# Cross-attention layer, two transformer decoder layers and an RWKV-style recurrent layer

A Trainium2 kernel in Tile, and a series of changes to it. Each change is traced through the code, then its result is given.

The 2048 tokens are kept in four SBUF tiles `xg`, one per group of 512 tokens, and the layers update them group by group in place, except that the last feed-forward part writes its result to the output. A first attention layer, two decoder layers with self-attention, cross-attention and an MLP, and a recurrent layer with its feed-forward part run one after another. In `attention`, keys and values are placed in zeroed ring tiles `kbd` and `vbd`, so that one matmul serves several heads; each `vbd` block carries two columns of ones, which makes the context matmul also deliver the softmax denominators. TensorE writes PSUM tiles of one or two banks, ScalarE and VectorE move results to SBUF, GpSimd does elementwise work on SBUF tiles, and DMAs load weights and rearrange layouts. Tile derives the semaphores from the accesses to each tile and gives slots to tiles by tag.

## The inputs

The reference program's inputs, by name, type and shape:

~~~text
x: float32 [32, 64, 256]
ctx_2048: float32 [32, 64, 256]
mask_1x1xSxS2_fc1: float32 [1, 1, 64, 64]
mask_Bx1xSxS2_ff1: float32 [32, 1, 64, 64]
L0_xattn_w_qk: float32 [64, 64]
L0_xattn_w_v: float32 [64, 64]
L0_xattn_b_v: float32 [64]
L0_xattn_w_t: float32 [64, 64]
L0_xattn_b_t: float32 [64]
L1_xattn_ln1_s: float32 [256]
L1_xattn_ln1_b: float32 [256]
L1_xattn_w_qkv: float32 [256, 768]
L1_xattn_b_qkv: float32 [768]
L1_xattn_w_ao: float32 [256, 256]
L1_xattn_b_ao: float32 [256]
L1_xattn_ln2_s: float32 [256]
L1_xattn_ln2_b: float32 [256]
L1_xattn_w_q: float32 [256, 256]
L1_xattn_b_q: float32 [256]
L1_xattn_w_kv: float32 [256, 512]
L1_xattn_b_kv: float32 [512]
L1_xattn_w_co: float32 [256, 256]
L1_xattn_b_co: float32 [256]
L1_xattn_ln3_s: float32 [256]
L1_xattn_ln3_b: float32 [256]
L1_xattn_w1: float32 [256, 1024]
L1_xattn_b1: float32 [1024]
L1_xattn_w2: float32 [1024, 256]
L1_xattn_b2: float32 [256]
L2_xattn_ln1_s: float32 [256]
L2_xattn_ln1_b: float32 [256]
L2_xattn_w_qkv: float32 [256, 768]
L2_xattn_b_qkv: float32 [768]
L2_xattn_w_ao: float32 [256, 256]
L2_xattn_b_ao: float32 [256]
L2_xattn_ln2_s: float32 [256]
L2_xattn_ln2_b: float32 [256]
L2_xattn_w_q: float32 [256, 256]
L2_xattn_b_q: float32 [256]
L2_xattn_w_kv: float32 [256, 512]
L2_xattn_b_kv: float32 [512]
L2_xattn_w_co: float32 [256, 256]
L2_xattn_b_co: float32 [256]
L2_xattn_ln3_s: float32 [256]
L2_xattn_ln3_b: float32 [256]
L2_xattn_w1: float32 [256, 1024]
L2_xattn_b1: float32 [1024]
L2_xattn_w2: float32 [1024, 256]
L2_xattn_b2: float32 [256]
L3_xattn_ln1_w: float32 [256]
L3_xattn_ln1_b: float32 [256]
L3_xattn_ln2_w: float32 [256]
L3_xattn_ln2_b: float32 [256]
L3_xattn_maa_x: float32 [256]
L3_xattn_maa_w1: float32 [256, 160]
L3_xattn_maa_w2: float32 [5, 32, 256]
L3_xattn_maa_stack: float32 [5, 256]
L3_xattn_time_decay: float32 [256]
L3_xattn_decay_w1: float32 [256, 64]
L3_xattn_decay_w2: float32 [64, 256]
L3_xattn_faaaa: float32 [32, 8]
L3_xattn_Wr: float32 [256, 256]
L3_xattn_Wk: float32 [256, 256]
L3_xattn_Wv: float32 [256, 256]
L3_xattn_Wg: float32 [256, 256]
L3_xattn_Wo: float32 [256, 256]
L3_xattn_gn_w: float32 [256]
L3_xattn_gn_b: float32 [256]
L3_xattn_ffn_maa_k: float32 [256]
L3_xattn_ffn_maa_r: float32 [256]
L3_xattn_ffn_Wk: float32 [256, 256]
L3_xattn_ffn_Wr: float32 [256, 256]
L3_xattn_ffn_Wv: float32 [256, 256]
~~~

## The kernel

This version passes the check below.

~~~python
from contextlib import ExitStack
import concourse.bass as bass
import concourse.tile as tile
from concourse import mybir
from concourse.masks import make_identity
from concourse._compat import with_exitstack
FP = mybir.dt.float32
AF = mybir.ActivationFunctionType
ALU = mybir.AluOpType
AX = mybir.AxisListType
B, S, E = 32, 64, 256
T = B * S
P = 128
NG = 4
NT = T // P // NG
GB = B // NG
GR = T // NG
NH, HD = 16, 16
FF = 4 * E
RH, RS = 32, 8
XM = 32
LN_EPS = 1e-5
_VEC_SIZES = [("L0_b_t", 1)]
for _l in ("L1", "L2"):
    _VEC_SIZES += [
        (f"{_l}_{n}", c)
        for n, c in [
            ("ln1_s", 2), ("ln1_b", 2), ("ln2_s", 2), ("ln2_b", 2), ("ln3_s", 2), ("ln3_b", 2),
            ("b_q1", 2), ("b_k1", 2), ("b_v1", 2), ("b_q2", 2), ("b_k2", 2), ("b_v2", 2), ("b1", 8),
        ]
    ]
_VEC_SIZES += [
    (f"L3_{n}", 2)
    for n in (
        "ln1_w", "ln1_b", "ln2_w", "ln2_b", "maa_x", "gn_w", "gn_b", "ffn_maa_k", "ffn_maa_r",
        "time_decay", "faaaa",
    )
] + [("L3_maa_stack", 10)]
VEC = {}
_at = 0
for _n, _c in _VEC_SIZES:
    VEC[_n] = _at
    _at += _c
NVEC = _at
ROWS = ["L1_b_ao", "L1_b_co", "L1_b2", "L2_b_ao", "L2_b_co", "L2_b2", "L0_b_v"]
ROW = {n: i for i, n in enumerate(ROWS)}
W3 = {n: i for i, n in enumerate(["Wk", "Wv", "Wr", "Wg", "Wo", "ffn_Wk", "ffn_Wr", "ffn_Wv"])}
@with_exitstack
def tile_xattn_stack(ctx: ExitStack, tc: tile.TileContext, a: dict, out: bass.AP):
    nc = tc.nc
    PSUM = bass.MemoryType.PSUM
    const = ctx.enter_context(tc.tile_pool(name="const", bufs=1))
    small = ctx.enter_context(tc.tile_pool(name="small", bufs=4))
    psum = ctx.enter_context(tc.tile_pool(name="psum", bufs=4, space=PSUM))
    dram = ctx.enter_context(tc.tile_pool(name="dram", bufs=2, space=bass.MemoryType.DRAM))
    def bank(name):
        return psum.tile([P, 512], FP, tag="mm", name=name)
    def two_banks(name):
        return psum.tile([P, 2, 512], FP, tag="sc", name=name, bufs=2)
    x_rows = a["x"].rearrange("(g j p) n -> g p j n", g=NG, p=P)
    y_rows = a["y"].rearrange("(g j p) n -> g p j n", g=NG, p=P)
    xg = [const.tile([P, NT, E], FP, name=f"x{g}") for g in range(NG)]
    bd = const.tile([P, 3, P], FP, name="bd")
    nc.vector.memset(bd, 0.0)
    for h in range(2):
        nc.scalar.dma_start(
            bd[h * S : (h + 1) * S, :, h * S : (h + 1) * S], a["l0w"].rearrange("w c o -> c w o")
        )
    for g in range(NG):
        nc.sync.dma_start(xg[g], x_rows[g])
    vecs = const.tile([P, NVEC], FP, name="vecs")
    nc.scalar.dma_start(vecs, a["vecs"])
    rows = const.tile([P, len(ROWS), E], FP, name="rows")
    nc.scalar.dma_start(rows, a["rows"].partition_broadcast(P))
    ident = const.tile([P, P], FP, name="ident")
    make_identity(nc, ident)
    half = const.tile([P, 8], FP, name="half")
    nc.vector.memset(half, -0.5)
    tiny = const.tile([P, 2], FP, name="tiny")
    nc.vector.memset(tiny[:, 0:1], 1e-7)
    nc.vector.memset(tiny[:, 1:2], LN_EPS)
    def vec(name, i=0):
        c = VEC[name] + i
        return vecs[:, c : c + 1]
    def row(name, n=None):
        r = rows[:, ROW[name], :]
        return r if n is None else r.unsqueeze(1).broadcast_to([P, n, E])
    qb = const.tile([P, 8], FP, name="qb")
    QB = {}
    for i, n in enumerate(("L1_b_q1", "L1_b_q2", "L2_b_q1", "L2_b_q2")):
        nc.vector.tensor_scalar(qb[:, 2 * i : 2 * i + 2], vecs[:, VEC[n] : VEC[n] + 2], 0.25, None, ALU.mult)
        QB[n] = 2 * i
    def layer0(g, pool, yg):
        for u in range(NT // 2):
            xq = pool.tile([P, 2, E], FP, tag="xq", name=f"xq_{g}_{u}")
            xk = pool.tile([P, 2, E], FP, tag="xk", name=f"xk_{g}_{u}")
            for dst, src in ((xq, yg), (xk, xg[g])):
                ps = bank(f"pqk_{g}_{u}")
                nc.tensor.matmul(ps, bd[:, 0, :], src[:, 2 * u : 2 * u + 2, :], start=True, stop=True)
                nc.scalar.copy(dst, ps.rearrange("p (j n) -> p j n", j=2))
            d = pool.tile([P, 2, E], FP, tag="d", name=f"d_{g}_{u}")
            for v in range(2):
                j = 2 * u + v
                ps = bank(f"pxv_{g}_{j}")
                for c in range(2):
                    nc.tensor.matmul(
                        ps[:, c * P : (c + 1) * P], xg[g][:, j, c * P : (c + 1) * P], bd[:, 1, :],
                        start=True, stop=True,
                    )
                xvT = pool.tile([P, 2, 2, S], FP, tag="xvT", name=f"xvT_{g}_{j}")
                nc.vector.tensor_tensor(
                    xvT.rearrange("p c h o -> p c (h o)"), ps[:, :E].rearrange("p (c o) -> p c o", c=2),
                    row("L0_b_v")[:, :P].unsqueeze(1).broadcast_to([P, 2, P]), ALU.add,
                )
                pe = two_banks(f"pe_{g}_{j}")
                for c in range(2):
                    for h in range(2):
                        hs = slice(h * S, (h + 1) * S)
                        nc.tensor.matmul(
                            pe[:, h, c * E : (c + 1) * E], xq[hs, v, c * P : (c + 1) * P], xk[hs, v, :],
                            start=True, stop=True,
                        )
                nmx = small.tile([P, 4], FP, tag="nmx", name=f"nmx_{g}_{j}")
                rs = small.tile([P, 4], FP, tag="rs", name=f"rs_{g}_{j}")
                att = pool.tile([P, 4, E], FP, tag="att", name=f"att_{g}_{j}")
                pe4 = pe.rearrange("p h (c m) -> p (h c) m", c=2)
                nc.vector.tensor_reduce(nmx, pe4, AX.X, ALU.max, negate=True)
                for i in range(4):
                    nc.scalar.activation(
                        att[:, i, :], pe4[:, i, :], AF.Exp, bias=nmx[:, i : i + 1], accum_out=rs[:, i : i + 1]
                    )
                ri = small.tile([P, 2, 2], FP, tag="ri", name=f"ri_{g}_{j}")
                nc.vector.reciprocal(ri.rearrange("p h c -> p (h c)"), rs)
                nc.gpsimd.tensor_tensor(
                    xvT, xvT, ri.rearrange("p h c -> p c h").unsqueeze(3).broadcast_to([P, 2, 2, S]), ALU.mult
                )
                pr = bank(f"pr_{g}_{j}")
                for c in range(2):
                    for h in range(2):
                        hs = slice(h * S, (h + 1) * S)
                        nc.tensor.matmul(
                            pr[hs, :E], xvT[:, c, h, :], att[:, 2 * h + c, :], start=(c == 0), stop=(c == 1)
                        )
                for c in range(2):
                    for h in range(2):
                        hs = slice(h * S, (h + 1) * S)
                        nc.tensor.matmul(
                            pr[hs, E:], ri[:, h, c : c + 1].broadcast_to([P, S]), att[:, 2 * h + c, :],
                            start=(c == 0), stop=(c == 1),
                        )
                den = pool.tile([P, E], FP, tag="den", name=f"den_{g}_{j}")
                nc.scalar.activation(den, pr[:, E:], AF.Identity, bias=tiny[:, 0:1])
                nc.vector.reciprocal(den, den)
                nc.vector.tensor_tensor(den, den, pr[:, :E], ALU.mult)
                nc.gpsimd.tensor_tensor(d[:, v, :], xg[g][:, j, :], den, ALU.subtract)
            ps = bank(f"pt_{g}_{u}")
            nc.tensor.matmul(ps, bd[:, 2, :], d, start=True, stop=True)
            r = pool.tile([P, 2, E], FP, tag="r", name=f"r_{g}_{u}")
            nc.scalar.activation(r, ps.rearrange("p (j n) -> p j n", j=2), AF.Relu, bias=vec("L0_b_t"))
            xs = xg[g][:, 2 * u : 2 * u + 2, :]
            nc.gpsimd.tensor_tensor(xs, xs, r, ALU.add)
    def layernorm_T(g, pool, scale, bias, dst, tag):
        stats = small.tile([P, NT, 6], FP, tag="stats", name=f"stats_{tag}")
        mv = small.tile([P, NT, 2], FP, tag="mv", name=f"mv_{tag}")
        for j in range(NT):
            nc.vector.bn_stats(stats[:, j, :], xg[g][:, j, :])
            nc.vector.bn_aggr(mv[:, j, :], stats[:, j, :])
        rstd = small.tile([P, NT], FP, tag="rstd", name=f"rstd_{tag}")
        nc.gpsimd.tensor_scalar(rstd, mv[:, :, 1], 1.0, LN_EPS, ALU.mult, ALU.add)
        nc.gpsimd.tensor_tensor(rstd, rstd, half[:, :NT], ALU.pow)
        xn = pool.tile([P, NT, E], FP, tag="xn", name=f"xn_{tag}", bufs=1)
        for j in range(NT):
            nc.vector.tensor_scalar(
                xn[:, j, :], xg[g][:, j, :], mv[:, j, 0:1], rstd[:, j : j + 1], ALU.subtract, ALU.mult
            )
        for c in range(2):
            ps = bank(f"pln_{tag}_{c}")
            for j in range(NT):
                nc.tensor.transpose(ps[:, j * P : (j + 1) * P], xn[:, j, c * P : (c + 1) * P], ident)
            d = dst(c)
            src = ps if len(d.shape) == 2 else ps.rearrange("p (b t) -> p b t", b=GB)
            nc.scalar.activation(d, src, AF.Identity, bias=vec(bias, c), scale=vec(scale, c))
    def project_T(ps, w, cols, src):
        for c in range(2):
            nc.tensor.matmul(ps, w[:, c, cols], src[:, c, :], start=(c == 0), stop=(c == 1))
    def project_rows(srcT, w, nk, done, tag):
        for u in range(NT // 2):
            ps = bank(f"prow_{tag}_{u}")
            for v in range(2):
                j = 2 * u + v
                for c in range(nk):
                    nc.tensor.matmul(
                        ps[:, v * E : (v + 1) * E], srcT[:, c, j * P : (j + 1) * P], w[:, c, :],
                        start=(c == 0), stop=(c == nk - 1),
                    )
            done(u, ps.rearrange("p (j n) -> p j n", j=2))
    def add_row(g, r):
        nc.gpsimd.tensor_tensor(xg[g], xg[g], r.unsqueeze(1).broadcast_to([P, NT, E]), ALU.add)
    def add_to_x(g):
        def done(u, ps):
            xs = xg[g][:, 2 * u : 2 * u + 2, :]
            nc.vector.tensor_tensor(xs, xs, ps, ALU.add)
        return done
    def attention(g, pool, qsrc, kvsrc, wq, wk, wv, wo, iqb, bk, mask, negm, kbds, vbds, tag):
        qT = pool.tile([P, 2, GR], FP, tag="qT", name=f"qT_{tag}")
        kT = pool.tile([P, 2, GR], FP, tag="kT", name=f"kT_{tag}")
        for o in range(2):
            cols = slice(o * P, (o + 1) * P)
            ps = bank(f"pk_{tag}_{o}")
            project_T(ps, wk, cols, kvsrc)
            nc.scalar.activation(kT[:, o, :], ps, AF.Identity, bias=vec(bk, o))
        kbd = kbds()
        for h in range(8):
            hs = slice(h * HD, (h + 1) * HD)
            nc.sync.dma_start(kbd[hs, :, h % 4, :], kT[hs, :, :])
        for o in range(2):
            cols = slice(o * P, (o + 1) * P)
            ps = bank(f"pq_{tag}_{o}")
            project_T(ps, wq, cols, qsrc)
            nc.scalar.activation(qT[:, o, :], ps, AF.Identity, bias=qb[:, iqb + o : iqb + o + 1], scale=0.25)
        vts = []
        for h4 in range(GB // 4):
            ps = bank(f"pv_{tag}_{h4}")
            for b in range(4):
                toks = slice((4 * h4 + b) * S, (4 * h4 + b + 1) * S)
                for hl in range(2):
                    for c in range(2):
                        nc.tensor.matmul(
                            ps[hl * S : (hl + 1) * S, b * P : (b + 1) * P],
                            kvsrc[:, c, toks], wv[:, c, hl * P : (hl + 1) * P],
                            start=(c == 0), stop=(c == 1),
                        )
            vt = vbds()
            for hl in range(2):
                hs = slice(hl * S, (hl + 1) * S)
                nc.scalar.copy(
                    vt[hs, :, :, hl * 17 : hl * 17 + HD],
                    ps[hs, :].rearrange("p (b n d) -> p b n d", b=4, n=8),
                )
            vts.append(vt)
        cT = pool.tile([P, 2, GR], FP, tag="cT", name=f"cT_{tag}")
        for j in range(NT):
            sc = two_banks(f"psc_{tag}_{j}")
            for c in range(2):
                for r in range(2):
                    rs_ = slice(r * S, (r + 1) * S)
                    for h in range(2):
                        toks = slice((2 * j + h) * S, (2 * j + h + 1) * S)
                        nc.tensor.matmul(
                            sc[h * S : (h + 1) * S, r, c * 256 : (c + 1) * 256].rearrange("p (i k) -> p i k", i=4),
                            qT[rs_, c, toks], kbd[rs_, c, :, toks], start=True, stop=True,
                        )
            s = pool.tile([P, NH, S], FP, tag="s", name=f"s_{tag}_{j}", bufs=3)
            nc.vector.tensor_tensor(
                s, sc.rearrange("p r (h k) -> p (r h) k", k=S),
                mask(j).unsqueeze(1).broadcast_to([P, NH, S]), ALU.mult,
            )
            nc.gpsimd.tensor_tensor(s, s, negm(j).unsqueeze(1).broadcast_to([P, NH, S]), ALU.add)
            mx = small.tile([P, NH], FP, tag="mx", name=f"mx_{tag}_{j}")
            nc.vector.tensor_reduce(mx, s, AX.X, ALU.max)
            for eng, hh in ((nc.vector, slice(0, 8)), (nc.gpsimd, slice(8, 16))):
                eng.tensor_tensor(
                    s[:, hh, :], s[:, hh, :], mx[:, hh].unsqueeze(2).broadcast_to([P, 8, S]), ALU.subtract
                )
            pT = pool.tile([P, 8, P], FP, tag="pT", name=f"pT_{tag}_{j}")
            for q in range(2):
                ps = bank(f"ppT_{tag}_{j}_{q}")
                for i in range(4):
                    k = 4 * q + i
                    nc.tensor.transpose(
                        ps[:, i * P : (i + 1) * P],
                        s[:, 2 * k : 2 * k + 2, :].rearrange("p h k -> p (h k)"), ident,
                    )
                nc.scalar.activation(
                    pT[:, 4 * q : 4 * q + 4, :].rearrange("p i k -> p (i k)"), ps, AF.Exp
                )
            pc = bank(f"pc_{tag}_{j}")
            for n in range(8):
                k = 4 * (n % 4 // 2) + 2 * (n // 4) + n % 2
                for h in range(2):
                    bl = 2 * j + h
                    nc.tensor.matmul(
                        pc[h * S : (h + 1) * S, n * 34 : (n + 1) * 34],
                        pT[:, k, h * S : (h + 1) * S], vts[bl // 4][:, bl % 4, n, :],
                        start=True, stop=True,
                    )
            pcv = pc[:, : 17 * NH].rearrange("p (h e) -> p h e", e=17)
            ri = small.tile([P, NH], FP, tag="ris", name=f"ris_{tag}_{j}")
            nc.vector.reciprocal(ri, pcv[:, :, 16])
            cn = pool.tile([P, NH, HD], FP, tag="cn", name=f"cn_{tag}_{j}")
            nc.vector.tensor_tensor(
                cn, pcv[:, :, :HD], ri.unsqueeze(2).broadcast_to([P, NH, HD]), ALU.mult
            )
            ps = bank(f"pcT_{tag}_{j}")
            for c in range(2):
                nc.tensor.transpose(
                    ps[:, c * P : (c + 1) * P],
                    cn[:, 8 * c : 8 * c + 8, :].rearrange("p h d -> p (h d)"), ident,
                )
            nc.scalar.copy(cT[:, :, j * P : (j + 1) * P], ps[:, :E].rearrange("p (c k) -> p c k", c=2))
        project_rows(cT, wo, 2, add_to_x(g), f"o_{tag}")
    def mlp(g, pool, lnT, w1, w2, b1, tag):
        hT = pool.tile([P, 8, GR], FP, tag="hT", name=f"hT_{tag}", bufs=1)
        for f in range(8):
            ps = bank(f"pf_{tag}_{f}")
            project_T(ps, w1, slice(f * P, (f + 1) * P), lnT)
            nc.scalar.activation(hT[:, f, :], ps, AF.Gelu_apprx_tanh, bias=vec(b1, f))
        project_rows(hT, w2, 8, add_to_x(g), f"f_{tag}")
    with tc.tile_pool(name="l0", bufs=2) as pool:
        for g in range(NG):
            yg = pool.tile([P, NT, E], FP, tag="y", name=f"y{g}")
            nc.sync.dma_start(yg, y_rows[g])
            layer0(g, pool, yg)
    with tc.tile_pool(name="lw", bufs=1) as wp, tc.tile_pool(name="lp", bufs=2) as pool:
        m1 = wp.tile([P, S], FP, name="m1")
        n1 = wp.tile([P, S], FP, name="n1")
        m2 = wp.tile([P, B // 2, S], FP, name="m2")
        n2 = wp.tile([P, B // 2, S], FP, name="n2")
        for h in range(2):
            nc.scalar.dma_start(m1[h * S : (h + 1) * S, :], a["m1"])
        nc.scalar.dma_start(m2, a["m2"].rearrange("(j p) k -> p j k", p=P))
        for m, n in ((m1, n1), (m2, n2)):
            nc.vector.tensor_scalar(n, m, 10000.0, -10000.0, ALU.mult, ALU.add)
        def ring(name, shape, n, fill=lambda t: None):
            tiles = []
            for i in range(n):
                t = wp.tile(shape, FP, name=f"{name}{i}")
                nc.gpsimd.memset(t, 0.0)
                fill(t)
                tiles.append(t)
            turn = [0]
            def take():
                turn[0] += 1
                return tiles[turn[0] % n]
            return take
        vbds = ring("vbd", [P, 4, 8, 34], 4, lambda t: [
            nc.gpsimd.memset(t[hl * S : (hl + 1) * S, :, :, hl * 17 + HD], 1.0) for hl in range(2)
        ])
        kbds = ring("kbd", [P, 2, 4, GR], 2)
        def weight(name, key, k, n, eng=nc.sync):
            w = wp.tile([P, k, n], FP, tag=name, name=f"{key}_t")
            eng.dma_start(w, a[key].rearrange("(c p) n -> p c n", p=P))
            return w
        def bias_row(name, key, bv, wo):
            r = wp.tile([P, E], FP, tag=f"br_{key}", name=name)
            ps = bank(f"p{name}")
            for c in range(2):
                nc.tensor.matmul(ps[:, :E], vec(bv, c).broadcast_to([P, P]), wo[:, c, :], start=(c == 0), stop=(c == 1))
            nc.vector.tensor_tensor(r, ps[:, :E], row(key), ALU.add)
            return r
        for li, L in enumerate(("L1", "L2")):
            wqk = weight("wqk", f"{L}_wqkv", 2, 3 * E)
            wao = weight("wao", f"{L}_w_ao", 2, E)
            wq2 = weight("wq2", f"{L}_w_q", 2, E)
            wkv = weight("wkv", f"{L}_w_kv", 2, 2 * E)
            wco = weight("wco", f"{L}_w_co", 2, E)
            w1 = weight("w1", f"{L}_w1", 2, FF)
            w2 = weight("w2", f"{L}_w2", 8, E)
            r1 = bias_row(f"r1_{L}", f"{L}_b_ao", f"{L}_b_v1", wao)
            r2 = bias_row(f"r2_{L}", f"{L}_b_co", f"{L}_b_v2", wco)
            for g in range(NG):
                t = f"{L}s{g}"
                lnT = pool.tile([P, 2, GR], FP, tag="lnT", name=f"lnT_{t}")
                layernorm_T(g, pool, f"{L}_ln1_s", f"{L}_ln1_b", lambda c: lnT[:, c, :], t)
                add_row(g, r1)
                attention(
                    g, pool, lnT, lnT, wqk[:, :, :E], wqk[:, :, E : 2 * E], wqk[:, :, 2 * E :], wao,
                    QB[f"{L}_b_q1"], f"{L}_b_k1", lambda j: m1, lambda j: n1, kbds, vbds, t,
                )
            for g in range(NG):
                t = f"{L}c{g}"
                ctxT = pool.tile([P, 2, GR], FP, tag="ctxT", name=f"ctxT_{t}")
                nc.sync.dma_start(ctxT, a["yT"].rearrange("(c p) t -> p c t", p=P)[:, :, g * GR : (g + 1) * GR])
                lnT = pool.tile([P, 2, GR], FP, tag="lnT", name=f"lnT_{t}")
                layernorm_T(g, pool, f"{L}_ln2_s", f"{L}_ln2_b", lambda c: lnT[:, c, :], t)
                add_row(g, r2)
                attention(
                    g, pool, lnT, ctxT, wq2, wkv[:, :, :E], wkv[:, :, E:], wco,
                    QB[f"{L}_b_q2"], f"{L}_b_k2",
                    lambda j: m2[:, g * NT + j, :], lambda j: n2[:, g * NT + j, :], kbds, vbds, t,
                )
            for g in range(NG):
                t = f"{L}m{g}"
                lnT = pool.tile([P, 2, GR], FP, tag="lnT", name=f"lnT_{t}")
                layernorm_T(g, pool, f"{L}_ln3_s", f"{L}_ln3_b", lambda c: lnT[:, c, :], t)
                add_row(g, row(f"{L}_b2"))
                mlp(g, pool, lnT, w1, w2, f"{L}_b1", t)
    w3p = ctx.enter_context(tc.tile_pool(name="w3", bufs=1))
    w3 = w3p.tile([P, 8, 2, E], FP, name="w3_t")
    for i in range(8):
        nc.sync.dma_start(w3[:, i], a["w3"][i].rearrange("(c p) n -> p c n", p=P))
    mw1 = w3p.tile([P, 2, 5 * XM], FP, name="mw1")
    nc.scalar.dma_start(mw1, a["maa_w1"].rearrange("(c p) n -> p c n", p=P))
    mw2a = w3p.tile([P, E], FP, name="mw2a")
    nc.scalar.dma_start(mw2a, a["maa_w2"][:P])
    mw2b = w3p.tile([XM, E], FP, name="mw2b")
    nc.scalar.dma_start(mw2b, a["maa_w2"][P:])
    dw1 = w3p.tile([P, 2, 64], FP, name="dw1")
    nc.scalar.dma_start(dw1, a["decay_w1"].rearrange("(c p) n -> p c n", p=P))
    dw2 = w3p.tile([64, E], FP, name="dw2")
    nc.scalar.dma_start(dw2, a["decay_w2"])
    st01 = w3p.tile([P, 2, B, 2], FP, name="st01")
    nc.scalar.dma_start(st01, a["st01"])
    s0 = w3p.tile([P, 2, RS, B], FP, name="s0")
    nc.scalar.dma_start(s0, a["s0"])
    sel = w3p.tile([P, 2, P], FP, name="sel")
    nc.scalar.dma_start(sel, a["sel"])
    selu = w3p.tile([P, 2, P], FP, name="selu")
    for c in range(2):
        nc.vector.tensor_scalar(selu[:, c], sel[:, c], vec("L3_faaaa", c), None, ALU.mult)
    avg = w3p.tile([P, P], FP, name="avg")
    nc.scalar.dma_start(avg, a["avg"])
    gnh = w3p.tile([P, 4], FP, name="gnh")
    nc.vector.tensor_scalar(gnh[:, 0:2], vecs[:, VEC["L3_gn_w"] : VEC["L3_gn_w"] + 2], 0.5, None, ALU.mult)
    nc.vector.tensor_scalar(gnh[:, 2:4], vecs[:, VEC["L3_gn_b"] : VEC["L3_gn_b"] + 2], 0.5, None, ALU.mult)
    out_rows = out.rearrange("(g j p) n -> g p j n", g=NG, p=P)
    def shifted(g, pool, ext, row_of_state, tag):
        nc.gpsimd.tensor_copy(ext[:, :, :, 0], st01[:, :, g * GB : (g + 1) * GB, row_of_state])
        sx = pool.tile([P, 2, GB, S], FP, tag="sx", name=f"sx_{tag}")
        for c in range(2):
            nc.gpsimd.tensor_tensor(sx[:, c], ext[:, c, :, :S], ext[:, c, :, 1:], ALU.subtract)
        return sx
    def by_batch(ap):
        return ap.rearrange("p (b t) -> p b t", b=GB)
    def mixed(dst, c, ext, sx, coef):
        nc.vector.scalar_tensor_tensor(by_batch(dst), sx[:, c], coef, ext[:, c, :, 1:], ALU.mult, ALU.add)
    def recurrent(g, pool):
        t = f"r{g}"
        ext = pool.tile([P, 2, GB, S + 1], FP, tag="ext", name=f"ext_{t}")
        layernorm_T(g, pool, "L3_ln1_w", "L3_ln1_b", lambda c: ext[:, c, :, 1:], t)
        sx = shifted(g, pool, ext, 1, t)
        xm = pool.tile([P, 2, GR], FP, tag="x5", name=f"xm_{t}", bufs=2)
        for c in range(2):
            mixed(xm[:, c, :], c, ext, sx, vec("L3_maa_x", c))
        ta = pool.tile([P, GR], FP, tag="ta", name=f"ta_{t}")
        tb4 = pool.tile([P, P], FP, tag="tb4", name=f"tb4_{t}")
        tb = pool.tile([XM, GR], FP, tag="tb", name=f"tb_{t}")
        ps = bank(f"pma_{t}")
        project_T(ps, mw1, slice(0, P), xm)
        nc.scalar.activation(ta, ps, AF.Tanh)
        ps = bank(f"pmb_{t}")
        for c in range(2):
            for q in range(4):
                nc.tensor.matmul(
                    ps[q * XM : (q + 1) * XM, :P], mw1[:, c, P:], xm[:, c, q * P : (q + 1) * P],
                    start=(c == 0), stop=(c == 1),
                )
        nc.scalar.activation(tb4, ps[:, :P], AF.Tanh)
        for q in range(4):
            nc.sync.dma_start(tb[:, q * P : (q + 1) * P], tb4[q * XM : (q + 1) * XM, :])
        def mix(m):
            x5 = pool.tile([P, 2, GR], FP, tag="x5", name=f"x5_{t}_{m}", bufs=2)
            for c in range(2):
                ps = bank(f"px5_{t}_{m}_{c}")
                cols = slice(c * P, (c + 1) * P)
                lw, rt = (mw2a, ta) if m < 4 else (mw2b, tb)
                part = slice((m % 4) * XM, (m % 4 + 1) * XM)
                nc.tensor.matmul(ps, lw[part, cols], rt[part, :], start=True, stop=True)
                d = by_batch(x5[:, c, :])
                nc.vector.scalar_tensor_tensor(
                    d, by_batch(ps), vec("L3_maa_stack", 2 * m + c), sx[:, c], ALU.add, ALU.mult
                )
                nc.gpsimd.tensor_tensor(d, d, ext[:, c, :, 1:], ALU.add)
            return x5
        def shift_in(dst, src, func=AF.Copy, **kw):
            nc.scalar.activation(dst[:, :, 1:], by_batch(src)[:, :, : S - 1], func, **kw)
        x5 = mix(2)
        vT = pool.tile([P, 2, GR], FP, tag="vT", name=f"vT_{t}")
        vsh = pool.tile([P, 2, GB, S], FP, tag="vsh", name=f"vsh_{t}")
        nc.gpsimd.memset(vsh[:, :, :, 0], 0.0)
        for o in range(2):
            ps = bank(f"pv_{t}_{o}")
            project_T(ps, w3[:, W3["Wv"]], slice(o * P, (o + 1) * P), x5)
            shift_in(vsh[:, o], ps)
            nc.scalar.copy(vT[:, o, :], ps)
        vd = dram.tile([2, P, GR], FP, tag="vd", name=f"vd_{t}")
        nc.sync.dma_start(vd.rearrange("c p t -> p c t"), vsh.rearrange("p c b t -> p c (b t)"))
        vb = []
        for c in range(2):
            v = pool.tile([P, RS, GR], FP, tag="vb", name=f"vb_{t}_{c}", bufs=2)
            src = vd.rearrange("e (i z h) t -> z h (e i) t", z=2, h=16)[c]
            for h in range(16):
                nc.sync.dma_start(
                    v[h * 8 : (h + 1) * 8], src[h].unsqueeze(0).broadcast_to([RS, RS, GR])
                )
            vb.append(v)
        x5 = mix(3)
        rT = pool.tile([P, 2, GR], FP, tag="rT", name=f"rT_{t}")
        for o in range(2):
            ps = bank(f"pr_{t}_{o}")
            project_T(ps, w3[:, W3["Wr"]], slice(o * P, (o + 1) * P), x5)
            nc.scalar.copy(rT[:, o, :], ps)
        x5 = mix(0)
        ksh = pool.tile([P, 2, GB, S], FP, tag="ksh", name=f"ksh_{t}")
        nc.gpsimd.memset(ksh[:, :, :, 0], 0.0)
        rk = pool.tile([P, 2, GR], FP, tag="rk", name=f"rk_{t}")
        for o in range(2):
            ps = bank(f"pk_{t}_{o}")
            project_T(ps, w3[:, W3["Wk"]], slice(o * P, (o + 1) * P), x5)
            shift_in(ksh[:, o], ps)
            nc.vector.tensor_tensor(rk[:, o, :], ps, rT[:, o, :], ALU.mult)
        x5 = mix(1)
        ps = bank(f"pdc_{t}")
        for c in range(2):
            for q in range(2):
                nc.tensor.matmul(
                    ps[q * 64 : (q + 1) * 64, :256], dw1[:, c, :], x5[:, c, q * 256 : (q + 1) * 256],
                    start=(c == 0), stop=(c == 1),
                )
        dT = pool.tile([64, GR], FP, tag="dT", name=f"dT_{t}")
        for q in range(2):
            nc.scalar.activation(dT[:, q * 256 : (q + 1) * 256], ps[q * 64 : (q + 1) * 64, :256], AF.Tanh)
        wsh = pool.tile([P, 2, GB, S], FP, tag="wsh", name=f"wsh_{t}")
        nc.gpsimd.memset(wsh[:, :, :, 0], 0.0)
        for c in range(2):
            ps = bank(f"pw_{t}_{c}")
            nc.tensor.matmul(ps, dw2[:, c * P : (c + 1) * P], dT, start=True, stop=True)
            nc.scalar.activation(ps, ps, AF.Exp, bias=vec("L3_time_decay", c))
            shift_in(wsh[:, c], ps, AF.Exp, scale=-1.0)
        x5 = mix(4)
        gt = pool.tile([P, 2, GR], FP, tag="gt", name=f"gt_{t}")
        for o in range(2):
            ps = bank(f"pg_{t}_{o}")
            project_T(ps, w3[:, W3["Wg"]], slice(o * P, (o + 1) * P), x5)
            nc.scalar.activation(gt[:, o, :], ps, AF.Tanh, scale=0.5)
            nc.vector.scalar_tensor_tensor(gt[:, o, :], gt[:, o, :], 1.0, ps, ALU.add, ALU.mult)
        pa = two_banks(f"pa_{t}")
        for c in range(2):
            v = vb[c]
            for e in range(2):
                ds = slice(4 * e, 4 * e + 4)
                eng = nc.gpsimd if e == 0 else nc.vector
                eng.tensor_tensor(
                    v[:, ds, :], v[:, ds, :],
                    ksh[:, c].rearrange("p b t -> p (b t)").unsqueeze(1).broadcast_to([P, 4, GR]), ALU.mult,
                )
            nc.gpsimd.tensor_copy(
                v.rearrange("p d (b t) -> p d b t", b=GB)[:, :, :, 0], s0[:, c, :, g * GB : (g + 1) * GB]
            )
            w_ = wsh[:, c].rearrange("p b t -> p (b t)")
            for d in range(RS):
                nc.vector.tensor_tensor_scan(v[:, d, :], w_, v[:, d, :], 0.0, ALU.mult, ALU.add)
            for e in range(2):
                ds = slice(4 * e, 4 * e + 4)
                eng = nc.gpsimd if e == 0 else nc.vector
                eng.tensor_tensor(
                    v[:, ds, :], v[:, ds, :], rT[:, c, :].unsqueeze(1).broadcast_to([P, 4, GR]), ALU.mult
                )
            for d in range(RS):
                nc.tensor.matmul(
                    pa[32 * (d % 4) : 32 * (d % 4) + 32, d // 4, :], sel[:, c, :32], v[:, d, :],
                    start=(c == 0), stop=(c == 1),
                )
        ps = bank(f"pcf_{t}")
        for c in range(2):
            nc.tensor.matmul(ps, selu[:, c, :], rk[:, c, :], start=(c == 0), stop=(c == 1))
        at = pool.tile([P, 2, GR], FP, tag="at", name=f"at_{t}")
        nc.vector.tensor_tensor(vT, vT, ps.unsqueeze(1).broadcast_to([P, 2, GR]), ALU.mult)
        nc.vector.tensor_tensor(at, vT, pa, ALU.add)
        hs = pool.tile([P, GR], FP, tag="hs", name=f"hs_{t}")
        nc.gpsimd.tensor_tensor(hs, at[:, 0, :], at[:, 1, :], ALU.add)
        ps = bank(f"pgm_{t}")
        nc.tensor.matmul(ps, avg, hs, start=True, stop=True)
        nc.vector.tensor_tensor(at, at, ps.unsqueeze(1).broadcast_to([P, 2, GR]), ALU.subtract)
        sq = pool.tile([P, 2, GR], FP, tag="sq", name=f"sq_{t}")
        nc.scalar.activation(sq, at, AF.Square)
        nc.gpsimd.tensor_tensor(hs, sq[:, 0, :], sq[:, 1, :], ALU.add)
        ps = bank(f"pgv_{t}")
        nc.tensor.matmul(ps, avg, hs, start=True, stop=True)
        rsd = pool.tile([P, GR], FP, tag="hs", name=f"rsd_{t}")
        nc.scalar.activation(rsd, ps, AF.Sqrt, bias=tiny[:, 1:2])
        nc.vector.reciprocal(rsd, rsd)
        for c in range(2):
            nc.vector.scalar_tensor_tensor(at[:, c, :], at[:, c, :], gnh[:, c : c + 1], rsd, ALU.mult, ALU.mult)
            nc.vector.scalar_tensor_tensor(
                at[:, c, :], at[:, c, :], gnh[:, 2 + c : 3 + c], gt[:, c, :], ALU.add, ALU.mult
            )
        project_rows(at, w3[:, W3["Wo"]], 2, add_to_x(g), f"wo_{t}")
    def feedforward(g, pool):
        t = f"q{g}"
        ext = pool.tile([P, 2, GB, S + 1], FP, tag="ext", name=f"ext_{t}")
        layernorm_T(g, pool, "L3_ln2_w", "L3_ln2_b", lambda c: ext[:, c, :, 1:], t)
        sx = shifted(g, pool, ext, 0, t)
        xk = pool.tile([P, 2, GR], FP, tag="x5", name=f"fxk_{t}", bufs=2)
        xr = pool.tile([P, 2, GR], FP, tag="x5", name=f"fxr_{t}", bufs=2)
        for c in range(2):
            mixed(xk[:, c, :], c, ext, sx, vec("L3_ffn_maa_k", c))
            mixed(xr[:, c, :], c, ext, sx, vec("L3_ffn_maa_r", c))
        kk = pool.tile([P, 2, GR], FP, tag="rk", name=f"kk_{t}")
        for o in range(2):
            ps = bank(f"pkk_{t}_{o}")
            project_T(ps, w3[:, W3["ffn_Wk"]], slice(o * P, (o + 1) * P), xk)
            nc.scalar.activation(kk[:, o, :], ps, AF.Relu)
            nc.scalar.activation(kk[:, o, :], kk[:, o, :], AF.Square)
        rr = pool.tile([P, NT, E], FP, tag="at", name=f"rr_{t}")
        def done_r(u, ps):
            nc.scalar.activation(rr[:, 2 * u : 2 * u + 2, :], ps, AF.Tanh, scale=0.5)
        project_rows(xr, w3[:, W3["ffn_Wr"]], 2, done_r, f"fr_{t}")
        def done_v(u, ps):
            js = slice(2 * u, 2 * u + 2)
            nc.vector.scalar_tensor_tensor(rr[:, js, :], rr[:, js, :], 1.0, ps, ALU.add, ALU.mult)
            nc.vector.scalar_tensor_tensor(
                rr[:, js, :], rr[:, js, :], 0.5, xg[g][:, js, :], ALU.mult, ALU.add
            )
            nc.sync.dma_start(out_rows[g][:, js, :], rr[:, js, :])
        project_rows(kk, w3[:, W3["ffn_Wv"]], 2, done_v, f"fv_{t}")
    with tc.tile_pool(name="r", bufs=1) as pool:
        for g in range(NG):
            recurrent(g, pool)
            feedforward(g, pool)
def _laid_out(i):
    import numpy as np
    i = {k.replace("_xattn_", "_"): np.asarray(v) for k, v in i.items()}
    by_pos = np.arange(E).reshape(RH, RS).T.reshape(E)
    w3 = {w: i[f"L3_{w}"].T for w in W3}
    w3["Wv"], w3["Wg"], w3["Wo"] = w3["Wv"][:, by_pos], w3["Wg"][:, by_pos], w3["Wo"][by_pos]
    y = i["ctx_2048"]
    n = {
        "x": i["x"].reshape(T, E),
        "y": y.reshape(T, E),
        "yT": y.reshape(T, E).T,
        "m1": i["mask_1x1xSxS2_fc1"].reshape(S, S),
        "m2": i["mask_Bx1xSxS2_ff1"].reshape(T, S),
        "l0w": np.stack([i[f"L0_{w}"].T for w in ("w_qk", "w_v", "w_t")]),
        "w3": np.stack([w3[w] for w in W3]),
        "maa_w1": i["L3_maa_w1"],
        "maa_w2": i["L3_maa_w2"].reshape(5 * XM, E),
        "decay_w1": i["L3_decay_w1"],
        "decay_w2": i["L3_decay_w2"],
        "st01": y[:, :2].reshape(B, 2, 2, P).transpose(3, 2, 0, 1),
        "s0": y[:, 2 : 2 + RS].reshape(B, 2, P, RS).transpose(2, 1, 3, 0),
    }
    p, m = np.arange(P)[:, None], np.arange(P)[None, :]
    n["sel"] = np.stack([(c * 16 + p // RS == m % RH) for c in range(2)], 1).astype(np.float32)
    n["avg"] = (p % RH == m % RH).astype(np.float32) / RS
    def by_parity(v):
        return v.reshape(*v.shape[:-1], NH // 2, 2, HD).swapaxes(-3, -2).reshape(v.shape)
    vecs = {"L0_b_t": np.concatenate([i["L0_b_t"]] * 2)}
    for l in ("L1", "L2"):
        w, b = i[f"{l}_w_qkv"], i[f"{l}_b_qkv"]
        n[f"{l}_wqkv"] = np.concatenate([w[:, : 2 * E], by_parity(w[:, 2 * E :])], 1)
        vecs[f"{l}_b_q1"], vecs[f"{l}_b_k1"], vecs[f"{l}_b_v1"] = b[:E], b[E : 2 * E], b[2 * E :]
        w, b = i[f"{l}_w_kv"], i[f"{l}_b_kv"]
        n[f"{l}_w_kv"] = np.concatenate([w[:, :E], by_parity(w[:, E:])], 1)
        vecs[f"{l}_b_q2"], vecs[f"{l}_b_k2"], vecs[f"{l}_b_v2"] = i[f"{l}_b_q"], b[:E], b[E:]
        for k in ("w_ao", "w_q", "w_co", "w1", "w2"):
            n[f"{l}_{k}"] = i[f"{l}_{k}"]
    given = {
        **i, **vecs, "L3_maa_stack": i["L3_maa_stack"].reshape(-1), "L3_faaaa": i["L3_faaaa"].reshape(-1),
        "L3_gn_w": i["L3_gn_w"][by_pos], "L3_gn_b": i["L3_gn_b"][by_pos],
    }
    n["vecs"] = np.concatenate([given[k].reshape(-1, P) for k, _ in _VEC_SIZES]).T
    rows = {**i, "L0_b_v": np.concatenate([i["L0_b_v"]] * 4)}
    n["rows"] = np.stack([rows[k] for k in ROWS])
    return {k: np.ascontiguousarray(v) for k, v in n.items()}
def kernel(**inputs):
    import concourse.bacc as bacc
    from concourse.bass_utils import run_bass_kernel_spmd
    nc = bacc.Bacc("TRN2", target_bir_lowering=False, num_devices=1)
    arrays, aps = {}, {}
    for name, v in _laid_out(inputs).items():
        arrays[f"in_{name}_dram"] = v
        aps[name] = nc.dram_tensor(f"in_{name}_dram", v.shape, mybir.dt.from_np(v.dtype), kind="ExternalInput").ap()
    out = nc.dram_tensor("out_0_dram", (T, E), FP, kind="ExternalOutput").ap()
    with tile.TileContext(nc) as tc:
        tile_xattn_stack(tc, aps, out)
    r = run_bass_kernel_spmd(nc, [arrays], core_ids=[0])
    return r.results[0]["out_0_dram"].reshape(B, S, E)
~~~

## The check

Each version is built for the chip and then run in the instruction-level simulator with its race detector on. The run must end, and the outputs must be finite and agree with the reference within bounds. A version can fail by a data race (a PSUM bank conflict among them), a semaphore race, a deadlock, NaN or inf, wrong values, a read of memory that it has not written, or a refusal by the build. The simulator fills memory that was never written with NaN and refuses most reads of bytes that still belong to an earlier tile. Tile gives a tile its slot at its first write; tiles of one tag take their slots in the order in which the code first writes them, while other ready work may be reordered; a deadlock over slots is found when the kernel is built.

## Change 1, to the kernel above

~~~diff
--- before.py
+++ after.py
@@ -79,6 +79,10 @@
     tiny = const.tile([P, 2], FP, name="tiny")
     nc.vector.memset(tiny[:, 0:1], 1e-7)
     nc.vector.memset(tiny[:, 1:2], LN_EPS)
+    oneblk = const.tile([P, 32], FP, name="oneblk")
+    nc.vector.memset(oneblk, 0.0)
+    for h in range(2):
+        nc.vector.memset(oneblk[h * S : (h + 1) * S, h * HD : (h + 1) * HD], 1.0)
     def vec(name, i=0):
         c = VEC[name] + i
         return vecs[:, c : c + 1]
@@ -234,7 +238,7 @@
             for hl in range(2):
                 hs = slice(hl * S, (hl + 1) * S)
                 nc.scalar.copy(
-                    vt[hs, :, :, hl * 17 : hl * 17 + HD],
+                    vt[hs, :, :, hl * HD : (hl + 1) * HD],
                     ps[hs, :].rearrange("p (b n d) -> p b n d", b=4, n=8),
                 )
             vts.append(vt)
~~~

The change adds a constant tile `oneblk` of zeros and ones and moves the column range of `vt` that receives each half of the values from `hl * 17` to `hl * HD`. Two things are to be checked: whether columns 16 and 33 of each `vt` block hold what `pcv[:, :, 16]` needs as a softmax denominator, and whether every value column lies where `pcv[:, :, :HD]` reads its head.

`ring` memsets each `vbd` tile to 0.0, and its `fill` puts 1.0 in column 16 on partitions 0–63 and in column 33 on partitions 64–127 of every 34-column block. The changed copy writes columns 0–15 for `hl` = 0 and columns 16–31 for `hl` = 1. Column 33 is untouched, so odd heads keep their denominator. Column 16 now holds ones on partitions 0–63 and, on partitions 64–127, value element 0 of the odd head. The context matmul contracts over all 128 partitions, so `pcv[:, :, 16]` of an even head is its sum of exponentials plus a signed weighted value of its neighbour. The true sum is at least 1, because the row maximum was subtracted; the mixed sum has no such bound and can cancel toward zero, which makes the reciprocal large.

`pcv[:, :, :HD]` reads columns 0–15 for an even head, and these are still right. For an odd head it reads columns 17–32, which now hold value elements 1–15 and then a zero. Each odd head is shifted by one element, and the output is wrong.

Verdict: it gives wrong values.

Result: the version gave wrong values.

~~~text
output 0 (32, 64, 256): relative error 1.236e+01 (under 2e-2 is asked for); farthest at (10, 38, 25): -4754.24755859375 for -0.6630534529685974
~~~

## Change 2, to the kernel above

~~~diff
--- before.py
+++ after.py
@@ -76,9 +76,15 @@
     make_identity(nc, ident)
     half = const.tile([P, 8], FP, name="half")
     nc.vector.memset(half, -0.5)
+    neg1 = const.tile([P, 1], FP, name="neg1")
+    nc.vector.memset(neg1, -1.0)
     tiny = const.tile([P, 2], FP, name="tiny")
     nc.vector.memset(tiny[:, 0:1], 1e-7)
     nc.vector.memset(tiny[:, 1:2], LN_EPS)
+    oneblk = const.tile([P, 32], FP, name="oneblk")
+    nc.vector.memset(oneblk, 0.0)
+    for h in range(2):
+        nc.vector.memset(oneblk[h * S : (h + 1) * S, h * HD : (h + 1) * HD], 1.0)
     def vec(name, i=0):
         c = VEC[name] + i
         return vecs[:, c : c + 1]
@@ -150,7 +156,7 @@
                         )
                 den = pool.tile([P, E], FP, tag="den", name=f"den_{g}_{j}")
                 nc.scalar.activation(den, pr[:, E:], AF.Identity, bias=tiny[:, 0:1])
-                nc.vector.reciprocal(den, den)
+                nc.gpsimd.tensor_tensor(den, den, neg1.broadcast_to([P, E]), ALU.pow)
                 nc.vector.tensor_tensor(den, den, pr[:, :E], ALU.mult)
                 nc.gpsimd.tensor_tensor(d[:, v, :], xg[g][:, j, :], den, ALU.subtract)
             ps = bank(f"pt_{g}_{u}")
@@ -234,7 +240,7 @@
             for hl in range(2):
                 hs = slice(hl * S, (hl + 1) * S)
                 nc.scalar.copy(
-                    vt[hs, :, :, hl * 17 : hl * 17 + HD],
+                    vt[hs, :, :, hl * HD : (hl + 1) * HD],
                     ps[hs, :].rearrange("p (b n d) -> p b n d", b=4, n=8),
                 )
             vts.append(vt)
@@ -275,29 +281,27 @@
                     pT[:, 4 * q : 4 * q + 4, :].rearrange("p i k -> p (i k)"), ps, AF.Exp
                 )
             pc = bank(f"pc_{tag}_{j}")
-            for n in range(8):
-                k = 4 * (n % 4 // 2) + 2 * (n // 4) + n % 2
+            pcv = pc.rearrange("p (z c k) -> p z c k", z=2, c=2)
+            for c in range(2):
                 for h in range(2):
                     bl = 2 * j + h
-                    nc.tensor.matmul(
-                        pc[h * S : (h + 1) * S, n * 34 : (n + 1) * 34],
-                        pT[:, k, h * S : (h + 1) * S], vts[bl // 4][:, bl % 4, n, :],
-                        start=True, stop=True,
-                    )
-            pcv = pc[:, : 17 * NH].rearrange("p (h e) -> p h e", e=17)
-            ri = small.tile([P, NH], FP, tag="ris", name=f"ris_{tag}_{j}")
-            nc.vector.reciprocal(ri, pcv[:, :, 16])
-            cn = pool.tile([P, NH, HD], FP, tag="cn", name=f"cn_{tag}_{j}")
-            nc.vector.tensor_tensor(
-                cn, pcv[:, :, :HD], ri.unsqueeze(2).broadcast_to([P, NH, HD]), ALU.mult
-            )
-            ps = bank(f"pcT_{tag}_{j}")
-            for c in range(2):
-                nc.tensor.transpose(
-                    ps[:, c * P : (c + 1) * P],
-                    cn[:, 8 * c : 8 * c + 8, :].rearrange("p h d -> p (h d)"), ident,
-                )
-            nc.scalar.copy(cT[:, :, j * P : (j + 1) * P], ps[:, :E].rearrange("p (c k) -> p c k", c=2))
+                    for n4 in range(4):
+                        n = 4 * c + n4
+                        k = 4 * (n4 // 2) + 2 * c + n4 % 2
+                        nc.tensor.matmul(
+                            pcv[32 * n4 : 32 * n4 + 32, 0, c, h * S : (h + 1) * S],
+                            vts[bl // 4][:, bl % 4, n, :], pT[:, k, h * S : (h + 1) * S],
+                            start=True, stop=True,
+                        )
+            pT4 = pT.rearrange("p (r c i) t -> p r i c t", r=2, c=2)
+            for n4 in range(4):
+                nc.tensor.matmul(
+                    pcv[32 * n4 : 32 * n4 + 32, 1], oneblk, pT4[:, n4 // 2, n4 % 2], start=True, stop=True
+                )
+            ri = pool.tile([P, 2, P], FP, tag="ris", name=f"ris_{tag}_{j}")
+            nc.scalar.copy(ri, pcv[:, 1])
+            nc.gpsimd.tensor_tensor(ri, ri, neg1.unsqueeze(2).broadcast_to([P, 2, P]), ALU.pow)
+            nc.vector.tensor_tensor(cT[:, :, j * P : (j + 1) * P], ri, pcv[:, 0], ALU.mult)
         project_rows(cT, wo, 2, add_to_x(g), f"o_{tag}")
     def mlp(g, pool, lnT, w1, w2, b1, tag):
         hT = pool.tile([P, 8, GR], FP, tag="hT", name=f"hT_{tag}", bufs=1)
@@ -321,21 +325,18 @@
         nc.scalar.dma_start(m2, a["m2"].rearrange("(j p) k -> p j k", p=P))
         for m, n in ((m1, n1), (m2, n2)):
             nc.vector.tensor_scalar(n, m, 10000.0, -10000.0, ALU.mult, ALU.add)
-        def ring(name, shape, n, fill=lambda t: None):
+        def ring(name, shape, n):
             tiles = []
             for i in range(n):
                 t = wp.tile(shape, FP, name=f"{name}{i}")
                 nc.gpsimd.memset(t, 0.0)
-                fill(t)
                 tiles.append(t)
             turn = [0]
             def take():
                 turn[0] += 1
                 return tiles[turn[0] % n]
             return take
-        vbds = ring("vbd", [P, 4, 8, 34], 4, lambda t: [
-            nc.gpsimd.memset(t[hl * S : (hl + 1) * S, :, :, hl * 17 + HD], 1.0) for hl in range(2)
-        ])
+        vbds = ring("vbd", [P, 4, 8, 2 * HD], 4)
         kbds = ring("kbd", [P, 2, 4, GR], 2)
         def weight(name, key, k, n, eng=nc.sync):
             w = wp.tile([P, k, n], FP, tag=name, name=f"{key}_t")
@@ -568,8 +569,8 @@
         ps = bank(f"pgv_{t}")
         nc.tensor.matmul(ps, avg, hs, start=True, stop=True)
         rsd = pool.tile([P, GR], FP, tag="hs", name=f"rsd_{t}")
-        nc.scalar.activation(rsd, ps, AF.Sqrt, bias=tiny[:, 1:2])
-        nc.vector.reciprocal(rsd, rsd)
+        nc.scalar.activation(rsd, ps, AF.Identity, bias=tiny[:, 1:2])
+        nc.gpsimd.tensor_tensor(rsd, rsd, half[:, 0:1].broadcast_to([P, GR]), ALU.pow)
         for c in range(2):
             nc.vector.scalar_tensor_tensor(at[:, c, :], at[:, c, :], gnh[:, c : c + 1], rsd, ALU.mult, ALU.mult)
             nc.vector.scalar_tensor_tensor(
~~~

The change computes the attention context already transposed, takes its denominators from matmuls with `oneblk`, and replaces the reciprocals of `den`, `ri` and `rsd` with `ALU.pow` on GpSimd. Two things are to be checked: whether the `pT`, `vts` and `pT4` indices put each head's numerator and denominator in the `cT` rows that `wo` expects, and whether every GpSimd `pow` operand lies in SBUF.

For chunk `c`, `n = 4 * c + n4`, and `k = 4 * (n4 // 2) + 2 * c + n4 % 2` is the old formula with `n4` for `n % 4`. `vts` is block diagonal: half `hl` fills columns 16·hl to 16·hl+15, zeros elsewhere. The matmul with `vts` as stationary operand therefore writes row 32·n4 + 16·hl + d, which is channel d of head 8c + 2·n4 + hl, in the order `wo` contracts. `pT4[:, n4 // 2, n4 % 2]` picks the same two `k` for c = 0 and 1, and `oneblk` sums half `hl` into those same rows. Numerators take 256 columns and denominators the other 256 of one bank. Every matmul is a complete group; a later `start=True` clears written-bits and leaves data, as the Trainium skill's page "PSUM — Partial Sum Buffer" states.

`den`, `ri` and `rsd` are SBUF tiles that ScalarE fills from PSUM before the `pow`; `neg1` and `half` are SBUF constants. GpSimd thus meets no PSUM operand. The bases are positive, so exponents -1 and -0.5 give the reciprocal and the inverse root.

Verdict: it passes the check.

Result: the version passed the check.

## Change 3, to the kernel above

~~~diff
--- before.py
+++ after.py
@@ -568,8 +568,8 @@
         ps = bank(f"pgv_{t}")
         nc.tensor.matmul(ps, avg, hs, start=True, stop=True)
         rsd = pool.tile([P, GR], FP, tag="hs", name=f"rsd_{t}")
-        nc.scalar.activation(rsd, ps, AF.Sqrt, bias=tiny[:, 1:2])
-        nc.vector.reciprocal(rsd, rsd)
+        nc.scalar.activation(rsd, ps, AF.Identity, bias=tiny[:, 1:2])
+        nc.gpsimd.tensor_tensor(rsd, rsd, half[:, 0:1].broadcast_to([P, GR]), ALU.pow)
         for c in range(2):
             nc.vector.scalar_tensor_tensor(at[:, c, :], at[:, c, :], gnh[:, c : c + 1], rsd, ALU.mult, ALU.mult)
             nc.vector.scalar_tensor_tensor(
~~~

The change replaces the `AF.Sqrt` activation and the VectorE reciprocal of `rsd` with an `AF.Identity` activation that adds the bias and a GpSimd `ALU.pow` with exponent `half[:, 0:1]`. Two things are to be checked: whether all operands of the GpSimd instruction lie in SBUF, and whether `rsd` holds the variance plus `LN_EPS` when it is raised to the power -0.5.

`rsd` comes from `pool.tile([P, GR], FP, tag="hs", ...)` in pool `r`, which is SBUF. `half` is a `const` tile of 8 columns memset to -0.5, and `half[:, 0:1]` is broadcast over the 512 columns. The PSUM tile `ps` is read only by the ScalarE activation. The GpSimd `pow` therefore has both inputs and its output in SBUF. `rsd` shares the single `hs` slot with the tile the `avg` matmul read; the first write of `rsd` depends on that matmul's `ps`, so the slot comes free without a circle.

`hs` is the sum of both halves of `sq`, and `avg` adds the four partitions with equal p % 32 and scales by 1/8. That is the mean of the 8 squares of a head, which is its variance, since `at` has already lost its mean. An activation computes func(scale·in + bias), as the Trainium skill's page "ScalarE: Activation LUTs" says, so `AF.Identity` with `tiny[:, 1:2]` leaves the variance plus 1e-5. This is positive, and its power -0.5 is the inverse standard deviation that the first of the two `gnh` lines multiplies by, for both values of `c`.

Verdict: it passes the check.

Result: the version passed the check.

## Change 4, to the kernel above

~~~diff
--- before.py
+++ after.py
@@ -76,6 +76,8 @@
     make_identity(nc, ident)
     half = const.tile([P, 8], FP, name="half")
     nc.vector.memset(half, -0.5)
+    neg1 = const.tile([P, 1], FP, name="neg1")
+    nc.vector.memset(neg1, -1.0)
     tiny = const.tile([P, 2], FP, name="tiny")
     nc.vector.memset(tiny[:, 0:1], 1e-7)
     nc.vector.memset(tiny[:, 1:2], LN_EPS)
@@ -326,7 +328,6 @@
             for i in range(n):
                 t = wp.tile(shape, FP, name=f"{name}{i}")
                 nc.gpsimd.memset(t, 0.0)
-                fill(t)
                 tiles.append(t)
             turn = [0]
             def take():
~~~

The change adds a constant tile `neg1` filled with -1.0 and removes the call `fill(t)` from `ring`. Two things are to be checked: whether the columns of the `vbd` tiles that produce `pcv[:, :, 16]` hold the value that `nc.vector.reciprocal` needs to see summed, and whether `neg1` takes a slot in `const` without disturbing the other constants.

`ring` memsets every `vbd` tile to 0.0. The lambda passed for `vbds` is what writes 1.0 into columns `hl * 17 + HD`, that is column 16 on partitions 0–63 and column 33 on partitions 64–127, and with the call gone it is never executed. The copies in `attention` write columns 0–15 and 17–32 of each 34-column block. Columns 16 and 33 therefore stay 0.0 on all 128 partitions.

The context matmul multiplies the exponentials in `pT` by these columns, so `pc` gets 0 at offsets 16 and 33 of each of the eight blocks. `pcv[:, :, 16]` is exactly those 16 columns, one per head, and `nc.vector.reciprocal(ri, pcv[:, :, 16])` divides by zero in every element of `ri`. The first such tile is that of `L1`, self-attention, group 0, `j` = 0.

`neg1` is a one-column tile of `const` under its own name, and its memset covers it whole. `half` and `tiny` are other tiles with their own memsets, so the constants are undisturbed; the zero denominators alone spoil the kernel.

Verdict: it produces NaN or inf.

Result: the version produced NaN or inf.

~~~text
NonfiniteError: ris_L1s0_0_977 has 32768 nonfinite elements, 100%
~~~

## Change 5, to the kernel above

~~~diff
--- before.py
+++ after.py
@@ -326,7 +326,6 @@
             for i in range(n):
                 t = wp.tile(shape, FP, name=f"{name}{i}")
                 nc.gpsimd.memset(t, 0.0)
-                fill(t)
                 tiles.append(t)
             turn = [0]
             def take():
~~~

The change removes the call `fill(t)` from the loop in `ring`, leaving the `fill` parameter and the lambda passed for `vbds` in place. Two things are to be checked: whether the `kbd` tiles still hold zeros outside the blocks that the DMAs write, and whether the columns `hl * 17 + HD` of the `vbd` tiles hold what the softmax denominator in `pcv[:, :, 16]` requires.

`kbds` is made by `ring("kbd", [P, 2, 4, GR], 2)`, whose `fill` is the default `lambda t: None`. Its tiles still get `nc.gpsimd.memset(t, 0.0)`. For each of the eight 16-partition blocks the DMAs write only slot `h % 4`, the same places at every turn, so the other slots keep their zeros and the scores are right.

`vbds` passes a lambda whose two memsets put 1.0 in column 16 on partitions 0–63 and in column 33 on partitions 64–127. With `fill(t)` gone the lambda is bound but not called, and the tiles hold only zeros at first. `nc.scalar.copy` then writes columns 0–15 for `hl` = 0 and 17–32 for `hl` = 1, which leaves columns 16 and 33 at 0.0 on every partition.

Each context matmul thus puts 0 in columns 16 and 33 of its 34-column block. `pcv[:, :, 16]` collects these for all 16 heads, and `nc.vector.reciprocal(ri, pcv[:, :, 16])` takes 1/0 in every element, beginning with `L1` self-attention, group 0, `j` = 0.

Verdict: it produces NaN or inf.

Result: the version produced NaN or inf.

~~~text
NonfiniteError: ris_L1s0_0_975 has 32768 nonfinite elements, 100%
~~~
